# A change to a kernel

A Trainium2 kernel in raw Bass. Each change is traced through the code before it is run; then its result is given, and at the end why.

## The inputs

From the reference program:

~~~python
kernel_name = 'mk_vit_tower_d2_tok_img768_r4_7344de'
~~~

The reference program's inputs, by name, type and shape:

~~~text
x: float32 [4, 96, 96, 3]
L0_tok_W0: float32 [192, 192]
L0_tok_b0: float32 [192]
L0_tok_W1: float32 [768, 192]
L0_tok_b1: float32 [192]
L0_tok_W2: float32 [3072, 192]
L0_tok_b2: float32 [192]
L0_attn_W_real: float32 [8, 192, 32]
L0_attn_W_imag: float32 [8, 192, 32]
L0_attn_pw1: float32 [8, 16, 192]
L0_attn_pb1: float32 [8, 16]
L0_attn_pw2: float32 [8, 16]
L0_attn_pb2: float32 [8]
L0_attn_m_real: float32 [8, 64, 32]
L0_attn_m_imag: float32 [8, 64, 32]
L0_attn_values: float32 [8, 64, 192]
L0_attn_gate_w: float32 [8, 1536]
L0_attn_gate_b: float32 [8]
L0_attn_out_w: float32 [192, 192]
L0_attn_out_b: float32 [192]
L0_attn_beta: float32 []
L0_attn_P_real: float32 [32, 32]
L0_attn_P_imag: float32 [32, 32]
L0_attn_C_real: float32 [32, 32]
L0_attn_C_imag: float32 [32, 32]
L0_attn_enc_r_w: float32 [32, 192]
L0_attn_enc_i_w: float32 [32, 192]
L0_attn_r_out_w: float32 [192, 64]
L0_attn_r_out_b: float32 [192]
L0_attn_ew1: float32 [3, 192, 192]
L0_attn_eb1: float32 [3, 192]
L0_attn_eg: float32 [3, 192]
L0_attn_ebt: float32 [3, 192]
L0_attn_ew2: float32 [3, 192, 192]
L0_attn_eb2: float32 [3, 192]
L0_attn_rw1: float32 [16, 192]
L0_attn_rb1: float32 [16]
L0_attn_rw2: float32 [3, 16]
L0_attn_rb2: float32 [3]
L0_ffn_router_w: float32 [192, 7]
L0_ffn_routing_bias: float32 [7]
L0_ffn_sw_gate: float32 [192, 384]
L0_ffn_sw_up: float32 [192, 384]
L0_ffn_sw_down: float32 [384, 192]
L0_ffn_rw_gate: float32 [7, 192, 384]
L0_ffn_rw_up: float32 [7, 192, 384]
L0_ffn_rw_down: float32 [7, 384, 192]
L1_attn_in_proj_weight: float32 [576, 192]
L1_attn_in_proj_bias: float32 [576]
L1_attn_logit_scale: float32 [12, 1, 1]
L1_attn_head_scale: float32 [12, 1, 1]
L1_attn_out_w: float32 [192, 192]
L1_attn_out_b: float32 [192]
L1_ffn_ln1_w: float32 [192]
L1_ffn_ln2_w: float32 [192]
L1_ffn_c_attn_w: float32 [576, 192]
L1_ffn_c_proj_w: float32 [192, 192]
L1_ffn_w_g: float32 [8, 192]
L1_ffn_c_fc: float32 [8, 192, 768]
L1_ffn_c_proj_e: float32 [8, 768, 192]
~~~

## The kernel

This version passes the check below. Parts that the changes do not touch are left out, as marked.

~~~python
from contextlib import ExitStack
import concourse.bass as bass
from concourse import mybir
F32 = mybir.dt.float32
BF16 = mybir.dt.bfloat16
ACT = mybir.ActivationFunctionType
ALU = mybir.AluOpType
X = mybir.AxisListType.X
B, IMG, C, D = 4, 96, 3, 192
SIDES = (8, 16, 32)
PATCHES = [(IMG // s) ** 2 for s in SIDES]
N = sum(PATCHES)
T = B * N
HALF = T // 2
TT = 126
NT = T // TT
DH = D // 2
S0H, S0D, S0S = 8, 32, 64
K0 = 3
FE, FI = 8, 384
AH, AD = 12, 16
ME, MI = 8, 768
CAP = 190
CT = CAP // 2
QT = 95
BANKS = 8
BANK = 512
EPS = 1e-5
NEG = -1.0e30
class Ring:
    def __init__(self, bank_full, emptied):
        self.bank_full, self.emptied = bank_full, emptied
        self.n = 0
        self.count = {k: 0 for k in emptied}
        self.at = {}
        self.order = []
        self.loops, self.bodies, self.before = {}, {}, {}
    def add(self, fills, times=1):
        first, base = self.n, dict(self.count)
        for key, eng in fills:
            self.count[eng] += 1
            self.at[key] = [self.n, eng, self.count[eng], len(fills) if times > 1 else 0, 0]
            self.order.append(key)
            self.n += 1
        if times > 1:
            assert len(fills) % BANKS == 0
            for z, (key, eng) in enumerate(fills):
                self.loops[key], self.bodies[key], self.before[key] = z, [f[0] for f in fills], base
                self.at[key][4] = self.count[eng] - base[eng]
            for eng in self.count:
                self.count[eng] += (times - 1) * (self.count[eng] - base[eng])
            self.n = first + times * len(fills)
            self.order += [fills[j][0] for j in range(len(fills))] * (times - 1)
    def bank(self, key):
        return self.at[key][0] % BANKS
    def full(self, key, i=0):
        pos, _, _, stride, _ = self.at[key]
        return self.bank_full, i * stride + (pos + 1) if stride else pos + 1
    def done(self, key, i=0, back=0):
        _, eng, nth, length, stride = self.at[key]
        nth -= back * stride
        assert nth > 0
        return self.emptied[eng], i * stride + nth if length else nth
    def free(self, key, i=0):
        pos, _, _, length, _ = self.at[key]
# ... lines 66 to 73 left out
        before = self.order[pos - BANKS]
        own, inside = self.at[before][0], self.at[before][3]
        return self.done(before, (pos - BANKS - own) // inside if inside else 0)
    def all_done(self, key):
        return [(self.emptied[e], n) for e, n in self.before[key].items() if n]
def vit_tower(nc, a, out):
    with ExitStack() as ctx:
        def sb(name, shape, dt=F32):
            return ctx.enter_context(nc.sbuf_tensor(name, shape, dt))
        def sem(name):
            return ctx.enter_context(nc.semaphore(name))
        psum = [ctx.enter_context(nc.psum_tensor(f"bank{i}", [128, BANK], F32)) for i in range(BANKS)]
        bank_full, emptied_v, emptied_s = sem("bank_full"), sem("emptied_v"), sem("emptied_s")
        ring = Ring(bank_full, {"v": emptied_v, "s": emptied_s})
        v_step = sem("v_step")
        ALL_LOADS = {}
        def loaded(name):
            if name not in ALL_LOADS:
                ALL_LOADS[name] = sem("ld_" + name)
            return ALL_LOADS[name], 16 * LOADS[name]
        ident = sb("ident", [128, 128])
# ... lines 95 to 97 left out
        big4 = sb("big4", [128, 6 * T])
        p8 = big4[0:DH, 0:1152].rearrange("p (k n) -> p k n", k=2)
        w8 = big4[0:DH, 1152:1536].rearrange("p (k n) -> p k n", k=2)
        p16 = big4[:, 1536:2400].rearrange("p (k n) -> p k n", k=6)
        w16 = big4[:, 2400:3552].rearrange("p (k n) -> p k n", k=6)
        gT = big4[0:DH + 1, :].rearrange("p (c t) -> p c t", c=6)
        arena = sb("arena", [128, 2, 2, 1536])
        arena_flat = arena[:, :, :, :].rearrange("p a b n -> p (a b n)")
        w32 = arena_flat[:, 0:24 * D].rearrange("p (k n) -> p k n", k=24)
        p32 = arena_flat[:, 24 * D:24 * D + 24 * 36].rearrange("p (k n) -> p k n", k=24)
        tokb = sb("tokb", [DH, 2, 3])
        e32 = sb("e32", [B * 9, D])
        h = sb("h", [TT, NT, D])
        xn = sb("xn", [TT, NT, D])
        xT = sb("xT", [DH + 1, 2, T])
        bn = sb("bn", [TT, 18, 6]); mv = sb("mv", [TT, 18, 2]); rstd = sb("rstd", [TT, 18])
        flnw = sb("flnw", [DH, 2, 2])
        rwt = sb("rwt", [DH, 2, 7]); rbias = sb("rbias", [TT, 7]); tri8 = sb("tri8", [TT, 64])
        pv = sb("pv", [TT, NT, 8]); sel = sb("sel", [TT, NT, 8]); cw = sb("cw", [TT, NT, 10])
        wqkv = sb("wqkv", [DH + 1, 2, 3 * D]); ow1 = sb("ow1", [DH + 1, 2, D])
        lsc = sb("lsc", [QT, AH]); hsc = sb("hsc", [QT, AH])
        ssum2 = sb("ssum2", [QT, 2, 4, 24]); lg2 = sb("lg2", [QT, 2, 4, 4, AH]); lmx2 = sb("lmx2", [QT, 2, 4, AH])
        wq2 = sb("wq2", [DH, 2, 768]); wv2 = sb("wv2", [DH, 2, D]); cpw = sb("cpw", [112, 3, D])
        xb = sb("xb", [DH, 2, 2, N])
        mx = sb("mx", [QT, 2, 4, 6]); psums = sb("psums", [QT, 2, 4, 6])
        maskA = sb("maskA", [QT, 474], BF16); maskB = sb("maskB", [QT, 378], BF16)
# ... lines 124 to 127 left out
        ew1 = sb("ew1", [DH + 1, 2, 576]); ew2 = sb("ew2", [DH + 1, 6, D])
        pw1 = sb("pw1", [DH, 2, 128]); pb1 = sb("pb1", [128, 1])
        pw2 = sb("pw2", [128, 8]); pb2 = sb("pb2", [TT, 8]); hones = sb("hones", [128, 2])
        mT = sb("mT", [128, 2, 4, 64]); msq = sb("msq", [128, 4 * 64 + 64]); mi = sb("mi", [128, 320])
        pc = sb("pc", [64, 2, 2, 32]); gg = sb("gg", [64, 2, 32]); gsb = sb("gsb", [64, 64])
        enU = sb("enU", [64, 2, 128]); utmp = sb("utmp", [64, 2, 32])
        owT = sb("owT", [DH, 2, D]); gwT = sb("gwT", [DH, 2, 4, 16])
# ... lines 135 to 137 left out
        big1 = sb("big1", [128, 4 * T])
        prT = big1[:, :].rearrange("p (j t) -> p j t", j=4)
        big2 = sb("big2", [128, 4 * T])
        sqT = big2[:, :].rearrange("p (j t) -> p j t", j=4)
        zT = sb("zT", [128, T])
        pn = sb("pn", [TT, NT, 16]); pp = sb("pp", [TT, NT, 8]); pa = sb("pa", [TT, NT, 8]); rr = sb("rr", [TT, NT, 8])
        ptok = sb("ptok", [TT, NT]); vtok = sb("vtok", [TT, NT]); vB = sb("vB", [TT, T])
        ovs = sb("ovs", [TT, 2304])
        ov2 = ovs[:, 0:2048].rearrange("p (a b n) -> p a b n", a=2, b=8)
        big3 = sb("big3", [128, NT * 576])
        att = big3[0:TT, 0:NT * 512].rearrange("p (t n) -> p t n", t=NT)
        x1 = big3[0:TT, :].rearrange("p (t n) -> p t n", t=NT)
        gts = sb("gts", [TT, NT, 8]); red = sb("red", [TT, NT]); gsum = sb("gsum", [TT, NT])
        h1 = sb("h1", [TT, NT, D]); h2 = sb("h2", [TT, NT, D])
        h1T = sb("h1T", [DH + 1, 2, T])
        encT = sb("encT", [DH, 2, 64]); qT0 = sb("qT0", [64, T]); qsq = sb("qsq", [64, T]); uu = sb("uu", [128, T])
        roW = sb("roW", [128, D]); rob = sb("rob", [TT, D]); ones = sb("ones", [128, 1]); sg4 = sb("sg4", [128, 1])
        imgL = sb("imgL", [2, TT]); imgR = sb("imgR", [2, HALF])
        nmax = sb("nmax", [TT, NT]); esum = sb("esum", [TT, NT]); ex = sb("ex", [TT, 2, HALF]); nei = sb("nei", [TT, NT])
# ... lines 157 to 163 left out
        qkv = [b[0:QT, 0:4 * 3 * D].rearrange("p (l n) -> p l n", l=4) for b in (big1, big2)]
# ... lines 165 to 169 left out
        PT = [b[0:QT, 0:36 * QT].rearrange("p (z n) -> p z n", z=36) for b in (big3, big4)]
# ... lines 171 to 176 left out
        xs = b3b[:, 0:3 * NT * D].rearrange("p (z t d) -> p z t d", z=3, t=NT)
        oh = b3b[:, 3 * NT * D:3 * NT * D + 2 * NT * CAP].rearrange("p (s t c) -> p s t c", s=2, t=NT)
        o1 = [b.rearrange("p t n -> p (t n)")[0:QT, 0:4 * D].rearrange("p (l n) -> p l n", l=4) for b in (h1[:, :, :], h2[:, :, :])]
        sqk0 = ovs[0:QT, 0:8 * D].rearrange("p (l n) -> p l n", l=4)
        sqk = [[sqk0[:, l, :] for l in range(4)],
               [b.rearrange("p a n -> p (a n)")[0:QT, z * 2 * D:(z + 1) * 2 * D] for b in (valT[:, :, :], wp[:, :, :]) for z in range(2)]]
        xe = big4[0:DH, 1536:1536 + 4 * CAP].rearrange("p (s k c) -> p s k c", s=2, k=2)
        eo = big4[0:CT, 2304:2304 + 4 * D].rearrange("p (s c d) -> p s c d", s=2, c=2)
        cmp = big4[0:TT, 3072:3072 + 128 * NT].rearrange("p (z t n) -> p z t n", z=2, t=NT)
        vrep = ex[:, :, :].rearrange("p a b -> p (a b)").rearrange("p (t n) -> p t n", t=NT)
        SQ = float(D) ** -0.5
        iters = FE // 2
        LOADS = dict(route=3, qkv=4, l1=5, caus=5, moe=5, mask=2, const=5, tok8=3, tok16=2, tok32=2, m=3, val=3, wp=4, small=6, b0=7, enc=3, ew1=2, ew2=3)
        LN = lambda name: [((name, g), "s") for g in range(NT // 2)]
        ring.add([(("emb", u, m), "s") for u in range(2) for m in range(2)])
        ring.add([(("e16", m), "s") for m in range(2)])
# ... lines 193 to 209 left out
        ring.add([((n, u), e) for u in range(2) for n, e in (("u1", "s"), ("u2", "v"))])
# ... lines 211 to 218 left out
        DN = [(0, 1), (2, 3), (4,), (5,)]
        CB = [(0, 1), (2,), (3,), (4,), (5,)]
        ring.add(LN("ln1"))
        ring.add([("rt", "v")])
        ring.add([((n, s, u, m), e) for s in range(2) for u in range(2) for m in range(3) for n, e in (("g", "s"), ("u", "v"))]
                 + [(("dn", s, z), "v") for s in range(2) for z in range(4)], times=FE // 2)
        ring.add(LN("ln2"))
        ring.add([((n, j, l), e) for j in range(2) for l in range(4) for n, e in (("qk", "s"), ("vv", "s"))])
        ring.add([(("oT", j, l), "s") for j in range(2) for l in range(4)])
        ring.add([(("op", t), "v") for t in range(NT)])
        ring.add(LN("ln3"))
        ring.add([f for s in range(2) for f in [(("q2", s, z), "s") for z in range(3)] + [(("v2", s, j), "v") for j in range(2)]]
                 + [((n, s, g), "s") for s in range(2) for g in range(4) for n in ("SA", "SB")]
                 + [(("PT", s, z), "vs"[z % 2]) for s in range(2) for z in range(8)]
                 + [(("yu", s, m), "v") for s in range(2) for m in range(3)], times=B // 2)
# ... lines 234 to 236 left out
        ring.add([(("d", s), "v") for s in range(2)] + [(("T", s, c), "s") for s in range(2) for c in range(2)]
                 + [(("fc", s, z), "s") for s in range(2) for z in range(3)] + [(("pj", s), "v") for s in range(2)]
                 + [(("cb", s, z), "v") for s in range(2) for z in range(5)], times=ME // 2)
        f_up = [sem(f"f_up{s}") for s in range(2)]; f_down = [sem(f"f_down{s}") for s in range(2)]
        m_fc = [sem(f"m_fc{s}") for s in range(2)]; m_pj = [sem(f"m_pj{s}") for s in range(2)]
        rsig_in = sem("rsig_in"); rsig = sem("rsig"); sqk_r = sem("sqk_r"); ssum_r = sem("ssum_r"); snorm = sem("snorm")
        lexp_in = sem("lexp_in"); lexp = sem("lexp"); lsexp_in = sem("lsexp_in"); lsexp = sem("lsexp"); o_ready = sem("o_ready")
# ... lines 244 to 247 left out
        xn_ready = sem("xn_ready")
# ... lines 249 to 258 left out
        def _(sp):
            def load(name, *pairs):
                s, n = loaded(name)
                assert len(pairs) * 16 == n, name
                for dst, src in pairs:
                    sp.dma_start(dst, src).then_inc(s, 16)
# ... lines 265 to 267 left out
            load("m", (mT[:, 0, :, :], a["m_re"]), (mT[:, 1, :, :], a["m_im"]), (pc[:, :, :, :], a["pc"]))
            load("tok16", (p16, a["p16"]), (w16, a["w16"]))
            load("val", (valT[:, :, :], a["valT"]), (owT[:, :, :], a["owT"]), (gwT[:, :, :, :], a["gwT"]))
            load("tok32", (p32, a["p32"]), (w32, a["w32"]))
            load("wp", (wp[:, :, :], a["wp"]), (pw1[:, :, :], a["pw1"]), (pb1[:, :], a["pb1"]), (pw2[:, :], a["pw2"]))
            load("b0", (pb2[:, :], a["pb2"].partition_broadcast(TT)), (gateb[:, :], a["gateb"].partition_broadcast(TT)),
                 (outb[:, :], a["outb"].partition_broadcast(TT)), (beta[:, :], a["beta"].partition_broadcast(TT)),
# ... lines 275 to 280 left out
            load("ew2", (ew2[0:DH, :, :], a["ew2"]), (ew2[DH:DH + 1, 0:6:2, :], a["eb2"]), (ew2[DH:DH + 1, 1:6:2, :], a["eb2"]))
            load("route", (rwt[:, :, :], a["rwt"]), (rbias[:, :], a["rbias"].partition_broadcast(TT)),
                 (tri8[:, :], a["tri8"].partition_broadcast(TT)))
            def f_load(s, layer, e):
                src = a[("fgu", "fdn")[layer]][bass.ds(e, 1), :, :].rearrange("o p n -> p (o n)")
                dst = arena[0:DH, s, 0, :] if layer == 0 else arena[:, s, 1, 0:3 * D]
                sp.dma_start(dst, src).then_inc((f_up, f_down)[layer][s], 16)
            def m_load(s, layer, e):
                src = a[("mfc", "mpj")[layer]][bass.ds(e, 1), :, :].rearrange("o p n -> p (o n)")
                dst = arena[0:DH, s, 0, :] if layer == 0 else arena[:, s, 1, 0:6 * D]
                sp.dma_start(dst, src).then_inc((m_fc, m_pj)[layer][s], 16)
            sp.wait_ge(*ring.full("e32"))
            for layer in range(2):
                for s in range(2):
                    f_load(s, layer, s)
            load("qkv", (wqkv[0:DH, :, :], a["wqkv"]), (wqkv[DH:DH + 1, 0, :], a["bqkv"]),
                 (ow1[0:DH, :, :], a["ow1"]), (ow1[DH:DH + 1, 0, :], a["ob1"]))
            load("l1", (lsc[:, :], a["lsc"].partition_broadcast(QT)), (hsc[:, :], a["hsc"].partition_broadcast(QT)),
                 (flnw[:, :, :], a["flnw"]), (wq2[:, :, :], a["wq2"]), (wv2[:, :, :], a["wv2"]))
            load("mask", (maskA[:, :], a["maskA"]), (maskB[:, :], a["maskB"]))
            load("moe", (cpw[:, :, :], a["cpw"]), (wg[:, :, :], a["wg"]), (tri[:, :], a["tri"]), (tones[:, :], a["tones"]),
                 (iota[:, :], a["iota"].partition_broadcast(TT)))
            with sp.Fori(0, FE // 2 - 1) as i:
                for layer in range(2):
                    for s in range(2):
                        sp.wait_ge(*ring.full((("u", s, 1, 2), ("dn", s, 3))[layer], i))
                        f_load(s, layer, 2 * i + 2 + s)
            for layer in range(2):
                for s in range(2):
                    sp.wait_ge(*ring.full((("u", s, 1, 2), ("dn", s, 3))[layer], FE // 2 - 1))
                    m_load(s, layer, s)
            with sp.Fori(0, ME // 2 - 1) as i:
                for layer in range(2):
                    for s in range(2):
# ... lines 315 to 320 left out
        def _(te):
            def take(key, i=0):
                w = ring.free(key, i)
                if w:
                    te.wait_ge(*w)
                return psum[ring.bank(key)]
            def acc(o, pairs, first=True, last=True):
                for k, (l, r) in enumerate(pairs):
                    mm = te.matmul(o, l, r, start=first and k == 0, stop=last and k == len(pairs) - 1)
                return mm
            def tr_pairs(name, src, xn_base):
                for g in range(NT // 2):
                    ps = take((name, g))
                    for q in range(2):
                        t = 2 * g + q
                        te.wait_ge(xn_ready, xn_base + t + 1)
                        for k in range(2):
                            c0 = k * 252 + q * TT
                            mm = te.transpose(ps[0:DH, c0:c0 + TT], src[:, t, k * DH:(k + 1) * DH], ident[0:TT, 0:TT])
                    mm.then_inc(bank_full, 1)
# ... lines 341 to 359 left out
                acc(ps[:, 0:D], [(valT[:, k, c * 128:(c + 1) * 128], owT[:, k, :]) for k in range(2)])
                acc(ps[:, D:D + 16], [(valT[:, k, c * 128:(c + 1) * 128], gwT[:, k, c, :]) for k in range(2)]).then_inc(bank_full, 1)
            te.wait_ge(*loaded("tok32"))
            acc(take("e32")[0:B * 9, 0:D], [(p32[:, k, :], w32[:, k, :]) for k in range(24)]).then_inc(bank_full, 1)
            ps = take("e32T")
            te.wait_ge(*ring.done("e32"))
            for k in range(2):
# ... lines 367 to 480 left out
                        mm = te.transpose(ps[0:DH, c0:c0 + TT], h2[:, t, k * DH:(k + 1) * DH], ident[0:TT, 0:TT])
                mm.then_inc(bank_full, 1)
            te.wait_ge(*ring.done(("h2T", 2)))
            te.wait_ge(ones_set, 3)
            def kr(k):
                return DH + 1 if k % 2 == 0 else DH
            for u in range(2):
# ... lines 488 to 505 left out
                        mm = te.transpose(ps[0:DH, t * TT:(t + 1) * TT], x1[:, 3 * u + t, c * DH:(c + 1) * DH], ident[0:TT, 0:TT])
                    mm.then_inc(bank_full, 1)
            te.wait_ge(*loaded("ew2"))
            for t in range(NT):
                te.wait_ge(*ring.done(("e1T", t // 3, 5)))
                for q in range(2):
                    ps = take(("y", t, q))
# ... lines 513 to 521 left out
            for t in range(NT):
                mm = acc(ps[0:TT, t * 7:t * 7 + 7], [(xT[0:DH, k, t * TT:(t + 1) * TT], rwt[:, k, :]) for k in range(2)])
            mm.then_inc(bank_full, 1)
            for w in ring.all_done(("g", 0, 0, 0)):
                te.wait_ge(*w)
            with te.Fori(0, FE // 2) as i:
                for s in range(2):
                    te.wait_ge(f_up[s], 16 * i + 16)
                    up = arena[0:DH, s, 0, :].rearrange("p (k g n) -> p k g n", k=2, g=2)
                    for u in range(2):
                        cs = slice(u * HALF, (u + 1) * HALF)
                        for m in range(3):
                            for z, nm_ in enumerate("gu"):
                                acc(take((nm_, s, u, m), i)[:, 0:HALF],
                                    [(up[:, k, z, m * 128:(m + 1) * 128], xT[0:DH, k, cs]) for k in range(2)]).then_inc(bank_full, 1)
                for s in range(2):
                    te.wait_ge(f_down[s], 16 * i + 16)
                    dn = arena[:, s, 1, 0:3 * D].rearrange("p (m n) -> p m n", m=3)
                    for z, tiles in enumerate(DN):
                        ps = take(("dn", s, z), i)
                        te.wait_ge(*ring.done(("u", s, min(z, 1), 2), i))
# ... lines 543 to 563 left out
                acc(take(("op", t))[0:TT, 0:D], [(h1T[0:kr(k), k, t * TT:(t + 1) * TT], ow1[0:kr(k), k, :]) for k in range(2)]).then_inc(bank_full, 1)
            tr_pairs("ln3", xn, 3 * NT)
            te.wait_ge(*loaded("l1"))
            te.wait_ge(*loaded("mask"))
            te.wait_ge(*loaded("small"))
            for w in ring.all_done(("q2", 0, 0)):
                te.wait_ge(*w)
# ... lines 571 to 638 left out
            with te.Fori(0, ME // 2) as i:
# ... lines 640 to 652 left out
                for s in range(2):
                    te.wait_ge(m_fc[s], 16 * i + 16)
                    te.wait_ge(*ring.done(("d", s), i))
                    fc = arena[0:DH, s, 0, :].rearrange("p (k n) -> p k n", k=2)
                    for z in range(3):
                        ps = take(("fc", s, z), i)
                        for q in range(2):
                            m = 2 * z + q
                            mm = acc(ps[:, q * CAP:(q + 1) * CAP], [(fc[:, k, m * 128:(m + 1) * 128], xe[:, s, k, :]) for k in range(2)])
                        mm.then_inc(bank_full, 1)
                for s in range(2):
                    te.wait_ge(m_pj[s], 16 * i + 16)
                    pj = arena[:, s, 1, 0:6 * D].rearrange("p (m n) -> p m n", m=6)
                    ps = take(("pj", s), i)
                    te.wait_ge(*ring.done(("fc", s, 2), i))
                    for c in range(2):
# ... lines 669 to 679 left out
        def _(ac):
            step = [0]
            def full(key, i=0):
                ac.wait_ge(*ring.full(key, i))
                return psum[ring.bank(key)]
            def evac_pairs(name, dst):
                for g in range(NT // 2):
                    ps = full((name, g))
                    ac.activation(dst[0:DH, :, g * 252:(g + 1) * 252], ps[0:DH, 0:504].rearrange("p (k t) -> p k t", k=2),
                                  ACT.Copy).then_inc(emptied_s, 1)
# ... lines 690 to 782 left out
            evac_pairs("ln1", xT)
            ac.wait_ge(rsig_in, 1)
            ac.activation(pv[:, :, 0:7], pv[:, :, 0:7], ACT.Sigmoid).then_inc(rsig, 1)
            with ac.Fori(0, FE // 2) as i:
                for s in range(2):
                    for u in range(2):
                        for m in range(3):
                            ps = full(("g", s, u, m), i)
                            ac.wait_ge(*ring.done(("u", 1 - s, u, m), i, back=1 - s))
# ... lines 792 to 816 left out
            def evac_scaled(name, w):
                for g in range(NT // 2):
                    ps = full((name, g))
                    for k in range(2):
                        it = ac.activation(xT[0:DH, k, g * 252:(g + 1) * 252], ps[0:DH, k * 252:(k + 1) * 252],
                                           ACT.Copy, scale=flnw[:, w, k:k + 1])
                    it.then_inc(emptied_s, 1)
# ... lines 824 to 840 left out
                        def weights(dst, src, z):
                            return ac.activation(dst, src, ACT.Exp, scale=float(AD) ** -0.5, bias=mx[:, s, g, z:z + 1],
                                                 accum_out=psums[:, s, g, z:z + 1])
# ... lines 844 to 869 left out
        def _(ve):
            n_step = [0]
            def st(inst):
                inst.then_inc(v_step, 1)
                n_step[0] += 1
            def own():
                ve.wait_ge(v_step, n_step[0])
            def full(key, i=0):
                ve.wait_ge(*ring.full(key, i))
                return psum[ring.bank(key)]
            def bc(ap, shape):
                return ap.unsqueeze(len(ap.shape)).to_broadcast(shape)
            def layernorm(var_n, src=h, dst=xn):
                for t in range(NT):
                    st(ve.bn_stats(bn[:, t, :], src[:, t, :]))
                own()
                for t in range(NT):
                    st(ve.bn_aggr(mv[:, t, :], bn[:, t, :]))
                own()
                ve.tensor_scalar(rstd[:, 0:NT], mv[:, 0:NT, 1], EPS, None, ALU.add).then_inc(var_ready, 1)
                ve.wait_ge(std_ready, var_n)
                st(ve.reciprocal(rstd[:, 0:NT], rstd[:, 0:NT]))
                own()
                for t in range(NT):
                    it = ve.tensor_scalar(dst[:, t, :], src[:, t, :], mv[:, t, 0:1], rstd[:, t:t + 1], ALU.subtract, ALU.mult)
                    if dst is xn:
                        it.then_inc(xn_ready, 1)
                    else:
                        st(it)
                own()
# ... lines 900 to 944 left out
                ps = full(("h0", t))
                ve.tensor_copy(h[:, t, :], ps[0:TT, 0:D]).then_inc(emptied_v, 1)
            ve.wait_ge(*ring.done(("h0", NT - 1)))
            ve.memset(gT[DH:DH + 1, :, :], 1.0).then_inc(ones_set, 1)
            layernorm(1)
            for j in range(4):
                for u in range(2):
# ... lines 952 to 1028 left out
            def coupled(t):
                n = HALF if t % 3 == 1 else N
                c0 = (t // 3) * HALF + (0 if t % 3 < 2 else N)
                ve.wait_ge(*ring.done(("S", t)))
                ve.tensor_tensor_reduce(ex[:, t % 2, 0:n], ex[:, t % 2, 0:n], vB[:, c0:c0 + n], 1.0, 0.0,
                                        ALU.mult, ALU.add, nei[:, t:t + 1]).then_inc(e_used, 1)
# ... lines 1035 to 1065 left out
            for t in range(NT):
                ps = full(("rs", t))
                ve.scalar_tensor_tensor(h2[:, t, :], ps[0:TT, 0:D], sc1[:, t:t + 1], h2[:, t, :], ALU.mult, ALU.add).then_inc(emptied_v, 1)
            ps = full("rl")
            ve.tensor_tensor(rg[:, :, :], ps[0:TT, 0:18].rearrange("p (t n) -> p t n", t=NT),
                             rb2[:, :].unsqueeze(1).to_broadcast([TT, NT, 3]), ALU.add).then_inc(emptied_v, 1)
            ve.wait_ge(*ring.done("rl"))
# ... lines 1073 to 1121 left out
                st(ve.tensor_reduce(sel[:, :, :], g_, X, ALU.add))
                own()
            layernorm(3)
            st(ve.memset(pv[:, :, 7:8], -1.0))
            st(ve.memset(cw[:, :, 7:8], 1.0))
            ve.wait_ge(*loaded("route"))
            ps = full("rt")
# ... lines 1129 to 1145 left out
            with ve.Fori(0, FE // 2) as i:
# ... lines 1147 to 1150 left out
                            ve.wait_ge(*ring.done(("g", s, u, m), i))
                            ve.tensor_tensor(aT[s][:, m, u * HALF:(u + 1) * HALF], ps[:, 0:HALF], sg[:, 3 * u + m, :],
                                             ALU.mult).then_inc(emptied_v, 1)
                for s in range(2):
                    ve.wait_ge(*ring.done(("dn", 1 - s, 3), i, back=1 - s))
                    for z, tiles in enumerate(DN):
                        ps = full(("dn", s, z), i)
# ... lines 1158 to 1221 left out
            def residual(name, to):
                for t in range(NT):
                    ps = full((name, t))
                    ve.tensor_tensor(to[:, t, :], ps[0:TT, 0:D], to[:, t, :], ALU.add).then_inc(emptied_v, 1)
                ve.wait_ge(*ring.done((name, NT - 1)))
# ... lines 1227 to 1239 left out
                def inverse(s, g):
                    ve.wait_ge(*ring.done(("SB", s, g), i))
                    ve.reciprocal(psums[:, s, g, :], psums[:, s, g, :]).then_inc(rsum, 1)
# ... lines 1243 to 1301 left out
            def one_hot(s, e):
                for t in range(NT):
                    it = ve.tensor_scalar(oh[:, s, t, :], iota[:, :], key[:, t, bass.ds(e, 1)], None, ALU.is_equal)
                it.then_inc(oh_r, 1)
# ... lines 1306 to 1331 left out
        def _(po):
# ... lines 1333 to 1336 left out
            for t in range(NT):
                po.wait_ge(*ring.done(("rs", t)))
                po.tensor_tensor(h[:, t, :], h[:, t, :], h2[:, t, :], ALU.add).then_inc(hb, 1)
            po.wait_ge(*ring.done(("vv", 1, 3)))
            for l in range(4):
                it = po.tensor_tensor(prod[1][:, l * 768:(l + 1) * 768].rearrange("p (m n) -> p m n", m=4),
                                      qkv[1][:, l:l + 1, 0:D].to_broadcast([QT, 4, D]), qkv[1][:, :, D:2 * D], ALU.mult)
# ... lines 1344 to 1360 left out
def lay_out(x, n):
    import numpy as np
    a = {}
    def put(name, v):
        v = np.ascontiguousarray(v)
        a[name] = v.astype(np.float32) if v.dtype == np.float64 else v
    def rows(w, p):
        return w.reshape(w.shape[0] // p, p, *w.shape[1:]).swapaxes(0, 1)
    for s, key, w, p in ((8, "8", "W0", DH), (16, "16", "W1", 128), (32, "32", "W2", 128)):
# ... lines 1370 to 1379 left out
    put("sgn", np.tile(np.repeat([1.0, -1.0], 32), 2)[:, None].astype(np.float32))
    put("sg4", np.repeat([1.0, 1.0, 1.0, -1.0], 32)[:, None].astype(np.float32))
    l0 = lambda k: n["L0_attn_" + k]
    mr, mi = (l0(k).reshape(4, 2, 64, 32).transpose(1, 3, 0, 2) for k in ("m_real", "m_imag"))
# ... lines 1384 to 1412 left out
    put("rwt", rows(f("router_w"), DH)); put("rbias", f("routing_bias"))
    put("tri8", (np.arange(8)[None, :] < np.arange(8)[:, None]).astype(np.float32).reshape(64))
    gu = np.stack([np.concatenate([f("rw_" + k), f("sw_" + k)[None]]) for k in ("gate", "up")], 2)
    put("fgu", gu.reshape(FE, 2, DH, 2 * FI).swapaxes(1, 2).reshape(FE, DH, 4 * FI))
    dn = np.concatenate([f("rw_down"), f("sw_down")[None]])
    put("fdn", dn.reshape(FE, 3, 128, D).swapaxes(1, 2).reshape(FE, 128, 3 * D))
    l1 = lambda k: n["L1_attn_" + k]
# ... lines 1420 to 1442 left out
def kernel(**inputs):
    import numpy as np
    import concourse.bacc as bacc
    from concourse.bass_utils import run_bass_kernel_spmd as run
    n = {k: np.asarray(v) for k, v in inputs.items()}
    arrays = lay_out(n.pop("x"), n)
    nc = bacc.Bacc("TRN2", target_bir_lowering=False, num_devices=1)
    aps = {k: nc.dram_tensor("in_" + k, v.shape, mybir.dt.from_np(v.dtype), kind="ExternalInput").ap() for k, v in arrays.items()}
    out = nc.dram_tensor("out", (B, N, D), F32, kind="ExternalOutput").ap()
    vit_tower(nc, aps, out)
    r = run(nc, [{"in_" + k: v for k, v in arrays.items()}], core_ids=[0])
    return r.results[0]["out"]
~~~

## The check

Each version is built for the chip and then run in the instruction-level simulator with its race detector on. The run must end, and the outputs must be finite and agree with the reference within bounds. A version can fail by a data race, a semaphore race, a deadlock, NaN or inf, wrong values, a read of memory that it has not written, or a refusal by the build. The simulator fills memory that was never written with NaN and refuses most reads of bytes that still belong to an earlier tile.

## Change 1, to the kernel above

~~~diff
--- before.py
+++ after.py
@@ -2,6 +2,7 @@
 import concourse.bass as bass
 from concourse import mybir
 F32 = mybir.dt.float32
+F32R = mybir.dt.float32r
 BF16 = mybir.dt.bfloat16
 ACT = mybir.ActivationFunctionType
 ALU = mybir.AluOpType
@@ -53,8 +54,9 @@
             self.order += [fills[j][0] for j in range(len(fills))] * (times - 1)
     def bank(self, key):
         return self.at[key][0] % BANKS
-    def full(self, key, i=0):
+    def full(self, key, i=0, back=0):
         pos, _, _, stride, _ = self.at[key]
+        pos -= back * stride
         return self.bank_full, i * stride + (pos + 1) if stride else pos + 1
     def done(self, key, i=0, back=0):
         _, eng, nth, length, stride = self.at[key]
@@ -101,10 +103,10 @@
         p16 = big4[:, 1536:2400].rearrange("p (k n) -> p k n", k=6)
         w16 = big4[:, 2400:3552].rearrange("p (k n) -> p k n", k=6)
         gT = big4[0:DH + 1, :].rearrange("p (c t) -> p c t", c=6)
-        arena = sb("arena", [128, 2, 2, 1536])
-        arena_flat = arena[:, :, :, :].rearrange("p a b n -> p (a b n)")
-        w32 = arena_flat[:, 0:24 * D].rearrange("p (k n) -> p k n", k=24)
-        p32 = arena_flat[:, 24 * D:24 * D + 24 * 36].rearrange("p (k n) -> p k n", k=24)
+        raw1 = sb("raw1", [128, 2 * 1536]); raw2 = sb("raw2", [128, 2, 1152])
+        rawf = raw1[:, 0:3 * 768].rearrange("p (c n) -> p c n", c=3)
+        xS = sb("xS", [128, 3, T], F32R)
+        wA = sb("wA", [128, 3, 768], F32R); wB = sb("wB", [128, 2, 768], F32R)
         tokb = sb("tokb", [DH, 2, 3])
         e32 = sb("e32", [B * 9, D])
         h = sb("h", [TT, NT, D])
@@ -114,10 +116,10 @@
         flnw = sb("flnw", [DH, 2, 2])
         rwt = sb("rwt", [DH, 2, 7]); rbias = sb("rbias", [TT, 7]); tri8 = sb("tri8", [TT, 64])
         pv = sb("pv", [TT, NT, 8]); sel = sb("sel", [TT, NT, 8]); cw = sb("cw", [TT, NT, 10])
-        wqkv = sb("wqkv", [DH + 1, 2, 3 * D]); ow1 = sb("ow1", [DH + 1, 2, D])
+        wqq = sb("wqq", [DH + 1, 1536]); ow1 = sb("ow1", [DH + 1, 2, D])
         lsc = sb("lsc", [QT, AH]); hsc = sb("hsc", [QT, AH])
         ssum2 = sb("ssum2", [QT, 2, 4, 24]); lg2 = sb("lg2", [QT, 2, 4, 4, AH]); lmx2 = sb("lmx2", [QT, 2, 4, AH])
-        wq2 = sb("wq2", [DH, 2, 768]); wv2 = sb("wv2", [DH, 2, D]); cpw = sb("cpw", [112, 3, D])
+        wv2 = sb("wv2", [DH, 2, D]); cpw = sb("cpw", [112, 3, D])
         xb = sb("xb", [DH, 2, 2, N])
         mx = sb("mx", [QT, 2, 4, 6]); psums = sb("psums", [QT, 2, 4, 6])
         maskA = sb("maskA", [QT, 474], BF16); maskB = sb("maskB", [QT, 378], BF16)
@@ -128,7 +130,7 @@
         ew1 = sb("ew1", [DH + 1, 2, 576]); ew2 = sb("ew2", [DH + 1, 6, D])
         pw1 = sb("pw1", [DH, 2, 128]); pb1 = sb("pb1", [128, 1])
         pw2 = sb("pw2", [128, 8]); pb2 = sb("pb2", [TT, 8]); hones = sb("hones", [128, 2])
-        mT = sb("mT", [128, 2, 4, 64]); msq = sb("msq", [128, 4 * 64 + 64]); mi = sb("mi", [128, 320])
+        mT = sb("mT", [128, 2, 4, 64])
         pc = sb("pc", [64, 2, 2, 32]); gg = sb("gg", [64, 2, 32]); gsb = sb("gsb", [64, 64])
         enU = sb("enU", [64, 2, 128]); utmp = sb("utmp", [64, 2, 32])
         owT = sb("owT", [DH, 2, D]); gwT = sb("gwT", [DH, 2, 4, 16])
@@ -139,7 +141,6 @@
         prT = big1[:, :].rearrange("p (j t) -> p j t", j=4)
         big2 = sb("big2", [128, 4 * T])
         sqT = big2[:, :].rearrange("p (j t) -> p j t", j=4)
-        zT = sb("zT", [128, T])
         pn = sb("pn", [TT, NT, 16]); pp = sb("pp", [TT, NT, 8]); pa = sb("pa", [TT, NT, 8]); rr = sb("rr", [TT, NT, 8])
         ptok = sb("ptok", [TT, NT]); vtok = sb("vtok", [TT, NT]); vB = sb("vB", [TT, T])
         ovs = sb("ovs", [TT, 2304])
@@ -150,7 +151,7 @@
         gts = sb("gts", [TT, NT, 8]); red = sb("red", [TT, NT]); gsum = sb("gsum", [TT, NT])
         h1 = sb("h1", [TT, NT, D]); h2 = sb("h2", [TT, NT, D])
         h1T = sb("h1T", [DH + 1, 2, T])
-        encT = sb("encT", [DH, 2, 64]); qT0 = sb("qT0", [64, T]); qsq = sb("qsq", [64, T]); uu = sb("uu", [128, T])
+        encT = sb("encT", [DH, 2, 64])
         roW = sb("roW", [128, D]); rob = sb("rob", [TT, D]); ones = sb("ones", [128, 1]); sg4 = sb("sg4", [128, 1])
         imgL = sb("imgL", [2, TT]); imgR = sb("imgR", [2, HALF])
         nmax = sb("nmax", [TT, NT]); esum = sb("esum", [TT, NT]); ex = sb("ex", [TT, 2, HALF]); nei = sb("nei", [TT, NT])
@@ -180,13 +181,20 @@
         sqk0 = ovs[0:QT, 0:8 * D].rearrange("p (l n) -> p l n", l=4)
         sqk = [[sqk0[:, l, :] for l in range(4)],
                [b.rearrange("p a n -> p (a n)")[0:QT, z * 2 * D:(z + 1) * 2 * D] for b in (valT[:, :, :], wp[:, :, :]) for z in range(2)]]
+        wqkv = wqq[:, 0:6 * D].rearrange("p (k n) -> p k n", k=2)
+        wq2 = wqq[0:DH, :].rearrange("p (k n) -> p k n", k=2)
+        zT, qT0, qsq, uu = (big4[0:r, z * T:(z + 1) * T] for z, r in enumerate((128, 64, 64, 128)))
+        msq, mi = big3[:, 1000:1320], big3[:, 1320:1640]
+        p32 = big3[:, 0:24 * 36].rearrange("p (k n) -> p k n", k=24)
+        w32 = [b[:, 0:12 * D].rearrange("p (k n) -> p k n", k=12) for b in (big1, big2)]
+        cat = big3[0:TT, 0:12 * D * NT // 6].rearrange("p (t n) -> p t n", t=NT)
         xe = big4[0:DH, 1536:1536 + 4 * CAP].rearrange("p (s k c) -> p s k c", s=2, k=2)
         eo = big4[0:CT, 2304:2304 + 4 * D].rearrange("p (s c d) -> p s c d", s=2, c=2)
         cmp = big4[0:TT, 3072:3072 + 128 * NT].rearrange("p (z t n) -> p z t n", z=2, t=NT)
         vrep = ex[:, :, :].rearrange("p a b -> p (a b)").rearrange("p (t n) -> p t n", t=NT)
         SQ = float(D) ** -0.5
         iters = FE // 2
-        LOADS = dict(route=3, qkv=4, l1=5, caus=5, moe=5, mask=2, const=5, tok8=3, tok16=2, tok32=2, m=3, val=3, wp=4, small=6, b0=7, enc=3, ew1=2, ew2=3)
+        LOADS = dict(route=3, qkv=4, l1=4, wq2=1, caus=5, moe=5, mask=2, const=5, tok8=3, tok16=2, tok32=3, m=3, val=3, wp=4, small=6, b0=7, enc=3, ew1=2, ew2=3)
         LN = lambda name: [((name, g), "s") for g in range(NT // 2)]
         ring.add([(("emb", u, m), "s") for u in range(2) for m in range(2)])
         ring.add([(("e16", m), "s") for m in range(2)])
@@ -220,8 +228,10 @@
         CB = [(0, 1), (2,), (3,), (4,), (5,)]
         ring.add(LN("ln1"))
         ring.add([("rt", "v")])
-        ring.add([((n, s, u, m), e) for s in range(2) for u in range(2) for m in range(3) for n, e in (("g", "s"), ("u", "v"))]
-                 + [(("dn", s, z), "v") for s in range(2) for z in range(4)], times=FE // 2)
+        ring.add([(("xs", t), "s") for t in range(NT)])
+        ring.add([f for s in range(2) for f in
+                  [((n, s, u, m), e) for u in range(2) for m in range(3) for n, e in (("g", "s"), ("u", "v"))]
+                  + [(("dn", s, z), "v") for z in range(4)]], times=FE // 2)
         ring.add(LN("ln2"))
         ring.add([((n, j, l), e) for j in range(2) for l in range(4) for n, e in (("qk", "s"), ("vv", "s"))])
         ring.add([(("oT", j, l), "s") for j in range(2) for l in range(4)])
@@ -237,7 +247,8 @@
         ring.add([(("d", s), "v") for s in range(2)] + [(("T", s, c), "s") for s in range(2) for c in range(2)]
                  + [(("fc", s, z), "s") for s in range(2) for z in range(3)] + [(("pj", s), "v") for s in range(2)]
                  + [(("cb", s, z), "v") for s in range(2) for z in range(5)], times=ME // 2)
-        f_up = [sem(f"f_up{s}") for s in range(2)]; f_down = [sem(f"f_down{s}") for s in range(2)]
+        f_up = sem("f_up"); f_wh = sem("f_wh"); f_split = sem("f_split"); cat_r = sem("cat_r")
+        f_down = [sem(f"f_down{s}") for s in range(2)]
         m_fc = [sem(f"m_fc{s}") for s in range(2)]; m_pj = [sem(f"m_pj{s}") for s in range(2)]
         rsig_in = sem("rsig_in"); rsig = sem("rsig"); sqk_r = sem("sqk_r"); ssum_r = sem("ssum_r"); snorm = sem("snorm")
         lexp_in = sem("lexp_in"); lexp = sem("lexp"); lsexp_in = sem("lsexp_in"); lsexp = sem("lsexp"); o_ready = sem("o_ready")
@@ -268,7 +279,7 @@
             load("m", (mT[:, 0, :, :], a["m_re"]), (mT[:, 1, :, :], a["m_im"]), (pc[:, :, :, :], a["pc"]))
             load("tok16", (p16, a["p16"]), (w16, a["w16"]))
             load("val", (valT[:, :, :], a["valT"]), (owT[:, :, :], a["owT"]), (gwT[:, :, :, :], a["gwT"]))
-            load("tok32", (p32, a["p32"]), (w32, a["w32"]))
+            load("tok32", (p32, a["p32"]), (w32[0], a["w32"][:, 0:12, :]), (w32[1], a["w32"][:, 12:24, :]))
             load("wp", (wp[:, :, :], a["wp"]), (pw1[:, :, :], a["pw1"]), (pb1[:, :], a["pb1"]), (pw2[:, :], a["pw2"]))
             load("b0", (pb2[:, :], a["pb2"].partition_broadcast(TT)), (gateb[:, :], a["gateb"].partition_broadcast(TT)),
                  (outb[:, :], a["outb"].partition_broadcast(TT)), (beta[:, :], a["beta"].partition_broadcast(TT)),
@@ -281,34 +292,41 @@
             load("ew2", (ew2[0:DH, :, :], a["ew2"]), (ew2[DH:DH + 1, 0:6:2, :], a["eb2"]), (ew2[DH:DH + 1, 1:6:2, :], a["eb2"]))
             load("route", (rwt[:, :, :], a["rwt"]), (rbias[:, :], a["rbias"].partition_broadcast(TT)),
                  (tri8[:, :], a["tri8"].partition_broadcast(TT)))
-            def f_load(s, layer, e):
-                src = a[("fgu", "fdn")[layer]][bass.ds(e, 1), :, :].rearrange("o p n -> p (o n)")
-                dst = arena[0:DH, s, 0, :] if layer == 0 else arena[:, s, 1, 0:3 * D]
-                sp.dma_start(dst, src).then_inc((f_up, f_down)[layer][s], 16)
+            def expert(dst, name, e, sem_):
+                sp.dma_start(dst, a[name][bass.ds(e, 1), :, :].rearrange("o p n -> p (o n)")).then_inc(sem_, 16)
+            def f_down_load(s, e):
+                expert(raw2[:, s, 0:3 * D], "fdn", e, f_down[s])
             def m_load(s, layer, e):
-                src = a[("mfc", "mpj")[layer]][bass.ds(e, 1), :, :].rearrange("o p n -> p (o n)")
-                dst = arena[0:DH, s, 0, :] if layer == 0 else arena[:, s, 1, 0:6 * D]
-                sp.dma_start(dst, src).then_inc((m_fc, m_pj)[layer][s], 16)
-            sp.wait_ge(*ring.full("e32"))
-            for layer in range(2):
-                for s in range(2):
-                    f_load(s, layer, s)
+                if layer == 0:
+                    expert(raw1[0:DH, s * 1536:(s + 1) * 1536], "mfc", e, m_fc[s])
+                else:
+                    expert(raw2[:, s, :], "mpj", e, m_pj[s])
+            expert(raw1[:, 0:3 * 768], "fgu", 0, f_up)
+            for s in range(2):
+                f_down_load(s, s)
             load("qkv", (wqkv[0:DH, :, :], a["wqkv"]), (wqkv[DH:DH + 1, 0, :], a["bqkv"]),
                  (ow1[0:DH, :, :], a["ow1"]), (ow1[DH:DH + 1, 0, :], a["ob1"]))
             load("l1", (lsc[:, :], a["lsc"].partition_broadcast(QT)), (hsc[:, :], a["hsc"].partition_broadcast(QT)),
-                 (flnw[:, :, :], a["flnw"]), (wq2[:, :, :], a["wq2"]), (wv2[:, :, :], a["wv2"]))
+                 (flnw[:, :, :], a["flnw"]), (wv2[:, :, :], a["wv2"]))
             load("mask", (maskA[:, :], a["maskA"]), (maskB[:, :], a["maskB"]))
             load("moe", (cpw[:, :, :], a["cpw"]), (wg[:, :, :], a["wg"]), (tri[:, :], a["tri"]), (tones[:, :], a["tones"]),
                  (iota[:, :], a["iota"].partition_broadcast(TT)))
+            sp.wait_ge(f_split, 1)
+            expert(raw1[:, 0:3 * 768], "fgu", 1, f_up)
             with sp.Fori(0, FE // 2 - 1) as i:
-                for layer in range(2):
-                    for s in range(2):
-                        sp.wait_ge(*ring.full((("u", s, 1, 2), ("dn", s, 3))[layer], i))
-                        f_load(s, layer, 2 * i + 2 + s)
-            for layer in range(2):
-                for s in range(2):
-                    sp.wait_ge(*ring.full((("u", s, 1, 2), ("dn", s, 3))[layer], FE // 2 - 1))
-                    m_load(s, layer, s)
+                for s in range(2):
+                    sp.wait_ge(f_split, 2 * i + s + 2)
+                    expert(raw1[:, 0:3 * 768], "fgu", 2 * i + s + 2, f_up)
+                    sp.wait_ge(*ring.full(("dn", s, 3), i))
+                    f_down_load(s, 2 * i + s + 2)
+            sp.wait_ge(f_split, FE)
+            for s in range(2):
+                m_load(s, 0, s)
+            for s in range(2):
+                sp.wait_ge(*ring.full(("dn", s, 3), FE // 2 - 1))
+                m_load(s, 1, s)
+            sp.wait_ge(*ring.full(("vv", 1, 3)))
+            load("wq2", (wq2, a["wq2"]))
             with sp.Fori(0, ME // 2 - 1) as i:
                 for layer in range(2):
                     for s in range(2):
@@ -360,7 +378,7 @@
                 acc(ps[:, 0:D], [(valT[:, k, c * 128:(c + 1) * 128], owT[:, k, :]) for k in range(2)])
                 acc(ps[:, D:D + 16], [(valT[:, k, c * 128:(c + 1) * 128], gwT[:, k, c, :]) for k in range(2)]).then_inc(bank_full, 1)
             te.wait_ge(*loaded("tok32"))
-            acc(take("e32")[0:B * 9, 0:D], [(p32[:, k, :], w32[:, k, :]) for k in range(24)]).then_inc(bank_full, 1)
+            acc(take("e32")[0:B * 9, 0:D], [(p32[:, k, :], w32[k // 12][:, k % 12, :]) for k in range(24)]).then_inc(bank_full, 1)
             ps = take("e32T")
             te.wait_ge(*ring.done("e32"))
             for k in range(2):
@@ -481,7 +499,7 @@
                         mm = te.transpose(ps[0:DH, c0:c0 + TT], h2[:, t, k * DH:(k + 1) * DH], ident[0:TT, 0:TT])
                 mm.then_inc(bank_full, 1)
             te.wait_ge(*ring.done(("h2T", 2)))
-            te.wait_ge(ones_set, 3)
+            te.wait_ge(ones_set, 2)
             def kr(k):
                 return DH + 1 if k % 2 == 0 else DH
             for u in range(2):
@@ -506,6 +524,7 @@
                         mm = te.transpose(ps[0:DH, t * TT:(t + 1) * TT], x1[:, 3 * u + t, c * DH:(c + 1) * DH], ident[0:TT, 0:TT])
                     mm.then_inc(bank_full, 1)
             te.wait_ge(*loaded("ew2"))
+            te.wait_ge(ones_set, 3)
             for t in range(NT):
                 te.wait_ge(*ring.done(("e1T", t // 3, 5)))
                 for q in range(2):
@@ -522,21 +541,27 @@
             for t in range(NT):
                 mm = acc(ps[0:TT, t * 7:t * 7 + 7], [(xT[0:DH, k, t * TT:(t + 1) * TT], rwt[:, k, :]) for k in range(2)])
             mm.then_inc(bank_full, 1)
+            te.wait_ge(cat_r, 1)
+            for t in range(NT):
+                ps = take(("xs", t))
+                for c in range(3):
+                    mm = te.transpose(ps[:, c * TT:(c + 1) * TT], cat[:, t, c * 128:(c + 1) * 128], ident[0:TT, 0:TT])
+                mm.then_inc(bank_full, 1)
             for w in ring.all_done(("g", 0, 0, 0)):
                 te.wait_ge(*w)
             with te.Fori(0, FE // 2) as i:
                 for s in range(2):
-                    te.wait_ge(f_up[s], 16 * i + 16)
-                    up = arena[0:DH, s, 0, :].rearrange("p (k g n) -> p k g n", k=2, g=2)
+                    te.wait_ge(f_split, 2 * i + s + 1)
                     for u in range(2):
                         cs = slice(u * HALF, (u + 1) * HALF)
                         for m in range(3):
                             for z, nm_ in enumerate("gu"):
+                                n = slice(z * FI + m * 128, z * FI + (m + 1) * 128)
                                 acc(take((nm_, s, u, m), i)[:, 0:HALF],
-                                    [(up[:, k, z, m * 128:(m + 1) * 128], xT[0:DH, k, cs]) for k in range(2)]).then_inc(bank_full, 1)
-                for s in range(2):
+                                    [(wA[:, c, n], xS[:, c, cs]) for c in range(3)] + [(wB[:, c, n], xS[:, c, cs]) for c in range(2)]
+                                    ).then_inc(bank_full, 1)
                     te.wait_ge(f_down[s], 16 * i + 16)
-                    dn = arena[:, s, 1, 0:3 * D].rearrange("p (m n) -> p m n", m=3)
+                    dn = raw2[:, s, 0:3 * D].rearrange("p (m n) -> p m n", m=3)
                     for z, tiles in enumerate(DN):
                         ps = take(("dn", s, z), i)
                         te.wait_ge(*ring.done(("u", s, min(z, 1), 2), i))
@@ -564,6 +589,7 @@
                 acc(take(("op", t))[0:TT, 0:D], [(h1T[0:kr(k), k, t * TT:(t + 1) * TT], ow1[0:kr(k), k, :]) for k in range(2)]).then_inc(bank_full, 1)
             tr_pairs("ln3", xn, 3 * NT)
             te.wait_ge(*loaded("l1"))
+            te.wait_ge(*loaded("wq2"))
             te.wait_ge(*loaded("mask"))
             te.wait_ge(*loaded("small"))
             for w in ring.all_done(("q2", 0, 0)):
@@ -653,7 +679,7 @@
                 for s in range(2):
                     te.wait_ge(m_fc[s], 16 * i + 16)
                     te.wait_ge(*ring.done(("d", s), i))
-                    fc = arena[0:DH, s, 0, :].rearrange("p (k n) -> p k n", k=2)
+                    fc = raw1[0:DH, s * 1536:(s + 1) * 1536].rearrange("p (k n) -> p k n", k=2)
                     for z in range(3):
                         ps = take(("fc", s, z), i)
                         for q in range(2):
@@ -662,7 +688,7 @@
                         mm.then_inc(bank_full, 1)
                 for s in range(2):
                     te.wait_ge(m_pj[s], 16 * i + 16)
-                    pj = arena[:, s, 1, 0:6 * D].rearrange("p (m n) -> p m n", m=6)
+                    pj = raw2[:, s, :].rearrange("p (m n) -> p m n", m=6)
                     ps = take(("pj", s), i)
                     te.wait_ge(*ring.done(("fc", s, 2), i))
                     for c in range(2):
@@ -783,8 +809,15 @@
             evac_pairs("ln1", xT)
             ac.wait_ge(rsig_in, 1)
             ac.activation(pv[:, :, 0:7], pv[:, :, 0:7], ACT.Sigmoid).then_inc(rsig, 1)
+            for t in range(NT):
+                ps = full(("xs", t))
+                ac.activation(xS[:, :, t * TT:(t + 1) * TT], ps[:, 0:3 * TT].rearrange("p (c t) -> p c t", c=3), ACT.Copy).then_inc(emptied_s, 1)
             with ac.Fori(0, FE // 2) as i:
                 for s in range(2):
+                    ac.wait_ge(*ring.full(("u", 1 - s, 1, 2), i, back=1 - s))
+                    ac.wait_ge(f_up, 32 * i + 16 * s + 16)
+                    for c in range(3):
+                        ac.activation(wA[:, c, :], rawf[:, c, :], ACT.Copy).then_inc(f_wh, 1)
                     for u in range(2):
                         for m in range(3):
                             ps = full(("g", s, u, m), i)
@@ -945,7 +978,6 @@
                 ps = full(("h0", t))
                 ve.tensor_copy(h[:, t, :], ps[0:TT, 0:D]).then_inc(emptied_v, 1)
             ve.wait_ge(*ring.done(("h0", NT - 1)))
-            ve.memset(gT[DH:DH + 1, :, :], 1.0).then_inc(ones_set, 1)
             layernorm(1)
             for j in range(4):
                 for u in range(2):
@@ -1066,6 +1098,7 @@
             for t in range(NT):
                 ps = full(("rs", t))
                 ve.scalar_tensor_tensor(h2[:, t, :], ps[0:TT, 0:D], sc1[:, t:t + 1], h2[:, t, :], ALU.mult, ALU.add).then_inc(emptied_v, 1)
+            ve.memset(gT[DH:DH + 1, :, :], 1.0).then_inc(ones_set, 1)
             ps = full("rl")
             ve.tensor_tensor(rg[:, :, :], ps[0:TT, 0:18].rearrange("p (t n) -> p t n", t=NT),
                              rb2[:, :].unsqueeze(1).to_broadcast([TT, NT, 3]), ALU.add).then_inc(emptied_v, 1)
@@ -1122,6 +1155,10 @@
                 st(ve.tensor_reduce(sel[:, :, :], g_, X, ALU.add))
                 own()
             layernorm(3)
+            ve.wait_ge(xn_ready, 2 * NT)
+            st(ve.tensor_copy(cat[:, :, 0:D].bitcast(F32R), xn[:, :, :]))
+            own()
+            ve.tensor_tensor(cat[:, :, D:2 * D], xn[:, :, :], cat[:, :, 0:D], ALU.subtract).then_inc(cat_r, 1)
             st(ve.memset(pv[:, :, 7:8], -1.0))
             st(ve.memset(cw[:, :, 7:8], 1.0))
             ve.wait_ge(*loaded("route"))
@@ -1151,7 +1188,6 @@
                             ve.wait_ge(*ring.done(("g", s, u, m), i))
                             ve.tensor_tensor(aT[s][:, m, u * HALF:(u + 1) * HALF], ps[:, 0:HALF], sg[:, 3 * u + m, :],
                                              ALU.mult).then_inc(emptied_v, 1)
-                for s in range(2):
                     ve.wait_ge(*ring.done(("dn", 1 - s, 3), i, back=1 - s))
                     for z, tiles in enumerate(DN):
                         ps = full(("dn", s, z), i)
@@ -1337,6 +1373,13 @@
             for t in range(NT):
                 po.wait_ge(*ring.done(("rs", t)))
                 po.tensor_tensor(h[:, t, :], h[:, t, :], h2[:, t, :], ALU.add).then_inc(hb, 1)
+            with po.Fori(0, FE // 2) as i:
+                for s in range(2):
+                    for c in range(2):
+                        po.wait_ge(f_wh, 6 * i + 3 * s + c + 1)
+                        it = po.tensor_tensor(wB[:, c, :], rawf[:, c, :], wA[:, c, :].bitcast(F32), ALU.subtract)
+                    po.wait_ge(f_wh, 6 * i + 3 * s + 3)
+                    it.then_inc(f_split, 1)
             po.wait_ge(*ring.done(("vv", 1, 3)))
             for l in range(4):
                 it = po.tensor_tensor(prod[1][:, l * 768:(l + 1) * 768].rearrange("p (m n) -> p m n", m=4),
@@ -1413,7 +1456,8 @@
     put("rwt", rows(f("router_w"), DH)); put("rbias", f("routing_bias"))
     put("tri8", (np.arange(8)[None, :] < np.arange(8)[:, None]).astype(np.float32).reshape(64))
     gu = np.stack([np.concatenate([f("rw_" + k), f("sw_" + k)[None]]) for k in ("gate", "up")], 2)
-    put("fgu", gu.reshape(FE, 2, DH, 2 * FI).swapaxes(1, 2).reshape(FE, DH, 4 * FI))
+    gu = gu.reshape(FE, D, 2 * FI)
+    put("fgu", np.concatenate([gu, gu], 1).reshape(FE, 3, 128, 2 * FI).swapaxes(1, 2).reshape(FE, 128, 6 * FI))
     dn = np.concatenate([f("rw_down"), f("sw_down")[None]])
     put("fdn", dn.reshape(FE, 3, 128, D).swapaxes(1, 2).reshape(FE, 128, 3 * D))
     l1 = lambda k: n["L1_attn_" + k]
~~~

### Trace

1. The diff, hunk by hunk.
- `F32R` is added; `Ring.full` gains `back`.
- `arena`, `w32`, `p32` go. `raw1`, `raw2`, `rawf` and the F32R tiles `xS`, `wA`, `wB` come.
- `wqkv` and `wq2` share `wqq`. `zT`, `qT0`, `qsq`, `uu` move into `big4`; `msq`, `mi`, `p32`, `cat` into `big3`; `w32` into `big1`/`big2`.
- `LOADS`: `l1` 4, `wq2` 1, `tok32` 3.
- Ring: six `xs` fills; the expert body is ordered per `s`.
- Semaphores: `f_up` becomes single; `f_wh`, `f_split`, `cat_r` are new.
- SP: new expert load order and a late `wq2` load.
- PE: split e32 operands, `ones_set` 2 then 3, `xs` transposes, five-term g/u matmuls.
- ACT: `xS` evacuation, `wA` rounding. DVE: moved gT memset, `cat`, one merged loop. Pool: `wB` residuals.
- Host: `fgu` stacked twice.

2. Arithmetic of the split. `cat` holds [x_hi, x_lo], 384 columns, as three chunks of 128. `fgu` becomes [W; W], 384 rows, as three chunks. `wA`·`xS` gives W_hi·x_hi + W_hi·x_lo. `wB` covers rows 0 to 255: W_lo·x_hi in full, plus 64 rows of W_lo·x_lo, a harmless small term. T = 756, NT = 6, HALF = 378, and `ps[:, 0:3*TT]` is 378 columns of a 512-column bank. The values are right if the operands are ready.

3. `cat`: does the DVE read its own `xn` too early? `ve.wait_ge(xn_ready, 2 * NT)` asks 12. `tr_pairs("ln3", xn, 3 * NT)` starts at 18, which puts three uses of six before it, and the layernorm ahead of the expert block is the second to count, so 12 means all six writes landed. `st(...)`, `own()` orders the high half before the subtraction, and `cat_r` is incremented by the subtraction. PE waits `cat_r` 1. Closed.

4. `raw1` loads share one semaphore `f_up`. Can two be in flight? Load e = 0 is issued freely into a new buffer. Load 1 waits `f_split` 1, which Pool gives only after `f_wh` 2, which ACT gives only after `f_up` 16. So at most one is in flight. ACT's waits at i = 0 are 16 and 32, at i = 1 48 and 64, at i = 3 112 and 128; eight loads make 128. Counts close.

5. Does ACT overwrite `wA` while PE reads the last expert's? ACT waits `ring.full(("u", 1 - s, 1, 2), i, back=1 - s)`. For s = 1 that is the last up matmul of s = 0 in the same trip; for s = 0 that of s = 1 one trip back. The body is 2 × 16 = 32 fills, so `back` takes 32 off. At i = 0, s = 0 the target lies in earlier fills and is already met. `wB` is protected through `f_wh`, incremented after that wait. Closed.

6. The hand-over from ACT and Pool to PE. ACT issues three copies, `ac.activation(wA[:, c, :], rawf[:, c, :], ACT.Copy).then_inc(f_wh, 1)`, for c = 0, 1, 2. Pool runs:
`po.wait_ge(f_wh, 6 * i + 3 * s + c + 1)` then `it = po.tensor_tensor(wB[:, c, :], ...)` for c = 0, 1, then
`po.wait_ge(f_wh, 6 * i + 3 * s + 3)` and `it.then_inc(f_split, 1)`.
By hand, i = 0, s = 0: wait 1, subtract chunk 0; wait 2, subtract chunk 1; wait 3; then the increment is hung on `it`, which is the chunk 1 subtraction. That instruction stands before the wait for 3. The Trainium skill's PSUM page says that updates attached to an engine instruction fire when that instruction completes. So `f_split` reaches 1 once chunk 1 is subtracted, having needed only `f_wh` 2. The wait for 3 holds back only Pool's later instructions.

7. Does another edge order ACT's chunk 2 copy before PE's read? PE waits `te.wait_ge(f_split, 2 * i + s + 1)`, then issues `[(wA[:, c, n], xS[:, c, cs]) for c in range(3)]`, reading `wA[:, 2, n]`. `take(("g", 0, 0, 0), 0)` waits for a fill eight earlier to be emptied, and the loop's entry waits `all_done`; both concern fills before the loop. ACT's evacuations of those precede its `wA` copies in program order, so they say nothing of chunk 2. The first evacuation ACT makes after chunk 2 is g itself, which follows the matmul. `f_up` is not waited on by PE. No path exists for the first matmul group.

8. A middle and last trip. i = 1, s = 0: Pool waits 7, 8, then 9, but `f_split` 3 follows only 8. i = 3, s = 1: waits 22, 23, 24; `f_split` 8 follows only 23. In each half the first g group's bank was last drained before chunk 2 was copied, so the hole repeats.

9. Could timing hide it? A Pool two-input subtraction of 768 elements takes about 2.6 cycles per element, roughly 1.7 µs, while one ACT copy is under 1 µs. Chunk 2 probably lands before Pool ends chunk 1, so values would likely be right. But duration is no ordering, and the check runs a race detector. The write and the read remain unordered.

10. The same hole on the source side: SP waits `f_split` 1 and then loads expert 1 over `raw1[:, 0:2304]`, while ACT's chunk 2 reads `rawf[:, 2, :]`, columns 1536 to 2303, with no edge between. The last `m_load(s, 0, s)` after `f_split` 8 has the same gap. Pool's own two reads are covered: every core takes its share of chunk 0 before chunk 1.

11. Remaining places. `wq2` is loaded after `ring.full(("vv", 1, 3))`, when PE has read `wqkv`; PE waits `loaded("wq2")`. Closed. In the merged loop, PE's down matmuls wait on `("u", s, min(z, 1), 2)`, which DVE gives before its own dn waits, so no cycle appears. `p32` and `w32` land in `big1`, `big2` and `big3`, and `e32` waits 48 for three loads; some of the later writers there are in left-out lines. The other `ones_set` increments are left out too.

12. Build questions. `xS`, `wA` and `wB` are written as F32R by ACT and Pool, in SBUF, so both matmul operands share that type. Pool touches no PSUM. Space: `raw1` + `raw2` less `arena` is −3072 bytes, `xS`, `wA`, `wB` +24432, `wqq` −4608, `msq`/`mi` −2560, the four moved tiles −12096: +2096 per partition net. The growth is small and the total cannot be formed from the printed lines.

13. Weighing. Steps 6 and 7 hold on every schedule, since no semaphore carries ACT's third copy to PE; step 10 is the same fault against the DMA. Wrong values are less likely, by step 9. A refusal by the build rests on nothing printed. The forecast is a data race on `wA[:, 2, :]` or `raw1` at the first expert.

Verdict before the run: it fails with a data race (chance of passing: 6 in 100).

### Result

The version failed with a data race.

~~~text
RaceCondition: Single-core race (core 0)
WRITE(raw1) without proper synchronization with prior op READ(raw1) which is Activation instruction #114, but this WRITE is only synchronized with Activation instructions through #113. The current op is SDMA packets on HWDGE queue of SP (qSPDynamicHW) engines 0,1,2,3,4,5,6,7,8,9,10,11,12,13,14,15 (#65 on engine 0).
Prior Instruction I-2395 : ACT Activation out=[dt.float32r@wA_set+1536:[[2304, 128], [1, 768]]] in=[dt.float32@raw1_set+1536:[[3072, 128], [1, 768]], 0, 1, 0] func=ActivationFunctionType.Copy  update:S[f_wh]++1
Current Instruction I-118 :  SP DMACopy wait:S[f_split]>=1 out=[dt.float32@raw1_set:[[3072, 128], [1, 2304]]] in=[dt.float32@in_fgu_set+294912:[[2304, 128], [1, 2304]]] queue=qSPDynamicHW mode=Copy oob_is_err=True cce_op=AluOpType.bypass single_packet=False ant_dge_precooked=True  update:S[f_up]+=16
~~~

## Trying a fix

Steps 6 and 10 found this fault. Activation #114 is ACT's chunk 2 copy, reading `raw1` from column 1536; SP's `S[f_split]>=1` covers ACT only through #113, chunk 1. The second subtraction, which carries the `f_split` increment, must itself start after the third copy.

~~~diff
--- before.py
+++ after.py
@@ -1377,7 +1377,6 @@
                 for s in range(2):
                     for c in range(2):
-                        po.wait_ge(f_wh, 6 * i + 3 * s + c + 1)
+                        po.wait_ge(f_wh, 6 * i + 3 * s + 2 * c + 1)
                         it = po.tensor_tensor(wB[:, c, :], rawf[:, c, :], wA[:, c, :].bitcast(F32), ALU.subtract)
-                    po.wait_ge(f_wh, 6 * i + 3 * s + 3)
                     it.then_inc(f_split, 1)
             po.wait_ge(*ring.done(("vv", 1, 3)))
~~~

Pool now waits for 1 and 3 in the first half, up to 22 and 24 in the last, so every `f_split` increment follows all three copies. That covers both PE's read of `wA[:, 2, :]` and SP's overwrite of `raw1`, including the last `m_load`. ACT's copies wait on nothing that Pool gives later, so no cycle appears, and no space is added. The remaining risk is a later fault in the aliased buffers or the F32R accuracy, which the first race hid. Chance of passing: 80 in 100.

The patched version passed the check.

The run confirms that carrying the increment on a subtraction held for the third copy lets the check pass; the patched version was not run on a chip. The patch cures the fault and keeps the change's split. It no longer lets Pool's chunk 1 subtraction overlap ACT's chunk 2 copy. Alternatively, PE and SP could each wait on `f_wh` directly, besides `f_split`.

## Why change 1 failed

The deciding rule, that an engine-attached update fires when its own instruction completes, is on the Trainium skill's PSUM page. A wait that stands after an instruction adds nothing to what that instruction's increment reports.

Before the change no relay stood between the load and its readers. PE waited on `f_up[s]` itself, and SP reloaded `arena[0:DH, s, 0, :]` only after `ring.full(("u", s, 1, 2), i)`, which PE's last matmul on that slice gave.

On a chip the order is missing too, and the architecture page calls unsynchronised access a real hazard. At the pages' rates ACT's copy (about 0.83 µs) would likely finish before Pool's subtraction (about 1.66 µs), so actual damage is unclear; not run.

The trace in hindsight. The forecast was right. Steps 6 and 10 decided it: step 6 found where the increment hangs, and step 10 named exactly the reported pair; steps 7 and 13 put PE's read of `wA` beside it. The space sum recounts to +2096 bytes and the `f_up` total to 128. Step 3's place of the layernorm as second to count is inferred from `3 * NT`, since other counting lines are left out; step 11 leaves later writers and other `ones_set` increments open. The patched version's pass supports those doubts closing in the simulator. The `wA` gap of step 7 was not the message's pair; the repaired wait removes it as well.

To carry over. When one engine relays another's progress through a semaphore, check that the instruction carrying the increment itself stands behind the last wait it is meant to report; a wait placed between that instruction and its `then_inc` line adds nothing to the increment.
